# A change to a kernel

A Trainium2 kernel in Tile for eight cores. Each change is traced through the code before it is run; then its result is given, and at the end why.

## The inputs

The reference program's inputs, by name, type and shape, before any split over the cores:

~~~text
L0_attn_a_x: bfloat16 [8, 512, 256]
L0_attn_a_W_q: bfloat16 [256, 256]
L0_attn_a_W_k: bfloat16 [256, 256]
L0_attn_a_W_v: bfloat16 [256, 256]
L0_attn_b_q_w: bfloat16 [16, 64, 256]
L0_attn_b_q_b: bfloat16 [16, 1, 64]
L0_attn_b_k_w: bfloat16 [16, 64, 256]
L0_attn_b_k_b: bfloat16 [16, 1, 64]
L0_attn_b_v_w: bfloat16 [16, 64, 256]
L0_attn_b_v_b: bfloat16 [16, 1, 64]
L0_attn_b_l_w: bfloat16 [256, 1024]
L0_attn_b_l_b: bfloat16 [1, 256]
L0_ffn_W_r: bfloat16 [256, 256]
L0_ffn_W_k: bfloat16 [256, 256]
L0_ffn_W_v: bfloat16 [256, 256]
L0_ffn_mu_r: bfloat16 [256]
L0_ffn_mu_k: bfloat16 [256]
~~~

## The kernel

This version passes the check below.

~~~python
from contextlib import ExitStack
from concourse import bass, mybir
from concourse.masks import make_identity
from concourse.replica_groups import get_dma_mask_from_physical, logical_to_physical_core_id
BF = mybir.dt.bfloat16
F32 = mybir.dt.float32
AF = mybir.ActivationFunctionType
OP = mybir.AluOpType
AX = mybir.AxisListType
ET = mybir.EngineType
CORES = ("core_a", "core_b", "hbm")
L_MIN, L_MAX = 1e-20, 1e30
def input_shard_spec():
    return {"L0_attn_a_x": (CORES, None, None)}
def kernel(tc, ins, outs):
    nc = tc.nc
    out = outs[0]
    x_in = ins["L0_attn_a_x"]
    with tc.sbuf_pool(name="const", bufs=1) as cst, tc.sbuf_pool(name="rot", bufs=3) as rot, \
            tc.psum_pool(name="ps", bufs=1) as ps, tc.sbuf_pool(name="attn", bufs=2) as at, \
            tc.manual_schedule(engines={ET.PE, ET.Activation, ET.DVE, ET.Pool}):
        def bank(shape, dtype, name):
            return ps.tile(shape, dtype, name=name, tag="s", bufs=4)
        def bank2(shape, dtype, name):
            return ps.tile(shape, dtype, name=name, tag="pp", bufs=2)
        pid = nc.sync.partition_id()
        x_sb = cst.tile([128, 4, 256], BF, name="x_sb")
        xr = x_in[0].rearrange("(t p) d -> p t d", p=128)
        nc.sync.dma_start(out=x_sb[:, 0:2, :], in_=xr[:, 0:2, :])
        nc.scalar.dma_start(out=x_sb[:, 2:4, :], in_=xr[:, 2:4, :])
        nat = {}
        def load_nat(key, eng):
            t = cst.tile([128, 2, 256], BF, name="nat_" + key)
            eng.dma_start(out=t[:], in_=ins["L0_attn_a_W_" + key].rearrange("(c p) d -> p c d", p=128))
            nat[key] = t
        load_nat("k", nc.sync)
        load_nat("v", nc.scalar)
        load_nat("q", nc.sync)
        small = cst.tile([20, 128], BF, name="small")
        nc.sync.dma_start(out=small[16:18, :], in_=ins["L0_ffn_mu_r"].rearrange("(c p) -> c p", p=128))
        nc.sync.dma_start(out=small[18:20, :], in_=ins["L0_ffn_mu_k"].rearrange("(c p) -> c p", p=128))
        nc.sync.dma_start(out=small[0:8, :], in_=ins["L0_attn_b_q_b"].rearrange("(c h) o p -> c (h o p)", h=2))
        nc.sync.dma_start(out=small[8:16, :], in_=ins["L0_attn_b_k_b"].rearrange("(c h) o p -> c (h o p)", h=2))
        raw = {}
        for key in ("k", "r", "v"):
            raw[key] = cst.tile([128, 2, 256], BF, name="raw_" + key)
            for dc in range(2):
                nc.sync.dma_start(out=raw[key][:, dc, :], in_=ins["L0_ffn_W_" + key][:, dc * 128 : dc * 128 + 128], transpose=True)
        WB = {k: cst.tile([128, 2, 1024], BF, name="wb_" + k) for k in ("q", "k", "v")}
        for w in ("q", "k", "v"):
            for dc in range(2):
                src = ins["L0_attn_b_%s_w" % w].rearrange("h p d -> (h p) d")
                nc.sync.dma_start(out=WB[w][:, dc, :], in_=src[:, dc * 128 : dc * 128 + 128], transpose=True)
        vb_bc = cst.tile([128, 1024], BF, name="vb_bc")
        lb_bc = cst.tile([128, 256], BF, name="lb_bc")
        nc.sync.dma_start(out=lb_bc[:], in_=ins["L0_attn_b_l_b"].rearrange("o n -> (o n)").partition_broadcast(128))
        nc.sync.dma_start(out=vb_bc[:], in_=ins["L0_attn_b_v_b"].rearrange("h o p -> (o h p)").partition_broadcast(128))
        LWT = cst.tile([128, 8, 256], BF, name="lwt")
        for c in range(8):
            nc.sync.dma_start(out=LWT[:, c, :], in_=ins["L0_attn_b_l_w"][:, c * 128 : c * 128 + 128], transpose=True)
        warm = cst.tile([128, 1], F32, name="warm")
        nhalf = cst.tile([128, 8], F32, name="nhalf")
        nc.vector.memset(nhalf[:], -0.5)
        nc.scalar.activation(out=warm[:], in_=nhalf[:, 0:1], func=AF.Exp)
        zeros = cst.tile([128, 512], BF, name="zeros")
        nc.vector.memset(zeros[:], 0.0)
        ident = cst.tile([128, 128], BF, name="ident")
        make_identity(nc, ident[:])
        accs = [ps.tile([128, 2, 256], F32, name="acc%d" % i) for i in range(2)]
        def acc(t):
            return accs[t // 2][:, t % 2, :]
        def keep_warm(n):
            for _ in range(n):
                nc.tensor.matmul(accs[1][:], lhsT=zeros[:, 0:128], rhs=zeros[:], start=True, stop=True, skip_group_check=True)
        keep_warm(6)
        ones_c = cst.tile([128, 128], BF, name="ones_c")
        nc.gpsimd.memset(ones_c[:], 1.0 / 512.0)
        every = cst.tile([128, 8, 4, 256], BF, name="every")
        x4 = cst.tile([128, 4, 256], BF, name="x4")
        WT = {k: cst.tile([128, 2, 256], BF, name="wt_" + k) for k in ("q", "k", "v", "fk", "fr", "fv", "fk2", "fr2")}
        smallT = cst.tile([128, 20], F32, name="smallT")
        omu = cst.tile([128, 4], F32, name="omu")
        xT2 = cst.tile([128, 2, 513], BF, name="xT2")
        xT4 = cst.tile([128, 2, 513], BF, name="xT4")
        nc.gpsimd.memset(xT2[:, :, 0:1], 0.0)
        nc.gpsimd.memset(xT4[:, :, 0:1], 0.0)
        class LN:
            def __init__(self, src, xT, off, t0, n, tag):
                self.src, self.xT, self.off, self.t0, self.n, self.tag = src, xT, off, t0, n, "%s%d" % (tag, t0)
                self.st = cst.tile([128, n, 6], F32, name="st" + self.tag)
                self.mv = cst.tile([128, n, 2], F32, name="mv" + self.tag)
                self.rs = cst.tile([128, n], F32, name="rs" + self.tag)
                self.ve = cst.tile([128, n], F32, name="ve" + self.tag)
                self.xn = cst.tile([128, n, 256], BF, name="xn" + self.tag)
                self.pt = {}
            def bn(self, src=None):
                for i in range(self.n):
                    a = src(self.t0 + i) if src else self.src[:, self.t0 + i, :]
                    nc.vector.bn_stats(out=self.st[:, i, :], in_=a)
            def pow(self):
                for i in range(self.n):
                    nc.vector.bn_aggr(out=self.mv[:, i, :], in_=self.st[:, i, :])
                nc.vector.tensor_scalar(out=self.ve[:], in0=self.mv[:, :, 1], scalar1=1e-5, scalar2=None, op0=OP.add)
                nc.gpsimd.tensor_tensor(out=self.rs[:], in0=self.ve[:], in1=nhalf[:, 0 : self.n], op=OP.pow)
            def norm(self, i=None, src=None):
                for i in range(self.n) if i is None else [i]:
                    nc.vector.tensor_scalar(
                        out=self.xn[:, i, :], in0=src(self.t0 + i) if src else self.src[:, self.t0 + i, :], scalar1=self.mv[:, i, 0:1], scalar2=self.rs[:, i : i + 1],
                        op0=OP.subtract, op1=OP.mult,
                    )
            def tr(self, i, eng):
                pt = bank([128, 2, 128], BF, "pt" + self.tag)
                for dc in range(2):
                    nc.tensor.transpose(pt[:, dc, :], self.xn[:, i, dc * 128 : dc * 128 + 128], ident[:])
                c = self.off + (self.t0 + i) * 128
                if eng == "v":
                    nc.vector.tensor_copy(out=self.xT[:, :, c : c + 128], in_=pt[:])
                else:
                    nc.scalar.copy(out=self.xT[:, :, c : c + 128], in_=pt[:])
        xT1 = cst.tile([128, 2, 512], BF, name="xT1")
        a0, a1 = LN(x_sb, xT1, 0, 0, 2, "1"), LN(x_sb, xT1, 0, 2, 2, "1")
        for a in (a0, a1):
            a.bn()
            a.pow()
        a0.norm()
        a1.norm()
        for n, key in enumerate(("k", "v", "q")):
            pt = (bank, bank2, bank2)[n]([128, 2, 256], BF, "ptw")
            for ec in range(2):
                for dc in range(2):
                    nc.tensor.transpose(pt[:, dc, ec * 128 : ec * 128 + 128], nat[key][:, ec, dc * 128 : dc * 128 + 128], ident[:])
            nc.scalar.copy(out=WT[key][:], in_=pt[:])
        keep_warm(1)
        a0.tr(0, "s")
        a0.tr(1, "s")
        keep_warm(1)
        a1.tr(0, "v")
        a1.tr(1, "s")
        ss = cst.tile([128, 2, 4], F32, name="ss")
        ssc = cst.tile([128, 2, 4], F32, name="ssc")
        rn = cst.tile([128, 2, 4], F32, name="rn")
        kv = cst.tile([128, 4, 256], BF, name="kv")
        pg = acc(0)
        PR, PQ = {}, {}
        def a_mm(key):
            for p in range(2):
                two = (bank2 if key == "q" else bank)([128, 2, 256], F32, "p" + key)
                PR[key, p] = two
                for i in range(2):
                    t = 2 * p + i
                    for dc in range(2):
                        nc.tensor.matmul(two[:, i, :], lhsT=xT1[:, dc, t * 128 : t * 128 + 128], rhs=WT[key][:, dc, :], start=dc == 0 and i == 0, stop=dc == 1, skip_group_check=True)
                    PQ[key, t] = two[:, i, :]
        vsb = cst.tile([128, 4, 256], BF, name="vsb")
        def a_sq(j, t):
            junk = rot.tile([128, 256], BF, name="junk")
            nc.scalar.activation(out=junk[:], in_=PQ["kq"[j], t], func=AF.Square, accum_out=ss[:, j, t : t + 1])
        def a_pow(j, t):
            nc.vector.tensor_scalar(out=ssc[:, j, t : t + 2], in0=ss[:, j, t : t + 2], scalar1=1e-24, scalar2=None, op0=OP.max)
            nc.gpsimd.tensor_tensor(out=rn[:, j, t : t + 2], in0=ssc[:, j, t : t + 2], in1=nhalf[:, 0:2], op=OP.pow)
        def a_kv(t):
            nc.vector.scalar_tensor_tensor(out=kv[:, t, :], in0=PQ["k", t], scalar=rn[:, 0, t : t + 1], in1=vsb[:, t, :], op0=OP.mult, op1=OP.mult)
            nc.tensor.matmul(pg, lhsT=ones_c[:], rhs=kv[:, t, :], start=t == 0, stop=t == 3)
        def fscale(key, dc, eng=None):
            mu = 2 if key[0] == "k" else 0
            sc = omu[:, mu + dc : mu + dc + 1] if len(key) == 2 else smallT[:, 16 + mu + dc : 17 + mu + dc]
            if eng is None:
                nc.scalar.activation(out=WT["f" + key][:, dc, :], in_=raw[key[0]][:, dc, :], func=AF.Copy, scale=sc)
            else:
                eng.tensor_scalar(out=WT["f" + key][:, dc, :], in0=raw[key[0]][:, dc, :], scalar1=sc, scalar2=None, op0=OP.mult)
        a_mm("k")
        a_mm("v")
        a_mm("q")
        for t in range(4):
            a_sq(0, t)
        a_pow(0, 0)
        nc.vector.tensor_copy(out=vsb[:, 0:2, :], in_=PR["v", 0][:])
        nc.scalar.copy(out=vsb[:, 2:4, :], in_=PR["v", 1][:])
        a_pow(0, 2)
        for t in range(4):
            a_sq(1, t)
        keep_warm(3)
        a_kv(0)
        a_kv(1)
        a_pow(1, 0)
        a_kv(2)
        a_kv(3)
        a_pow(1, 2)
        QS = {}
        for t in range(2):
            QS[t] = rot.tile([128, 256], BF, name="qs", bufs=2)
            nc.vector.tensor_scalar(out=QS[t][:], in0=PQ["q", t], scalar1=rn[:, 1, t : t + 1], scalar2=None, op0=OP.mult)
        pts = bank([128, 20], BF, "pts")
        nc.tensor.transpose(pts[:], small[:], ident[0:20, 0:20])
        gf = cst.tile([128, 256], BF, name="gf")
        nc.scalar.copy(out=gf[:], in_=pg)
        qs2 = cst.tile([128, 256], BF, name="qs2")
        nc.scalar.activation(out=qs2[:], in_=PQ["q", 2], func=AF.Copy, scale=rn[:, 1, 2:3])
        nc.scalar.copy(out=smallT[:], in_=pts[:])
        keep_warm(11)
        x1 = cst.tile([128, 4, 256], BF, name="x1")
        b0, b1 = LN(x1, xT2, 1, 0, 2, "2"), LN(x1, xT2, 1, 2, 2, "2")
        QG = {}
        def x1_mul(t):
            QG[t] = rot.tile([128, 256], BF, name="qg", bufs=4)
            if t in QS:
                nc.vector.tensor_tensor(out=QG[t][:], in0=QS[t][:], in1=gf[:], op=OP.mult)
                return
            nc.vector.scalar_tensor_tensor(out=QG[t][:], in0=PQ["q", t], scalar=rn[:, 1, t : t + 1], in1=gf[:], op0=OP.mult, op1=OP.mult)
        def x1_add(t, eng):
            eng.tensor_tensor(out=x1[:, t, :], in0=QG[t][:], in1=x_sb[:, t, :], op=OP.add)
        x1_mul(0)
        x1_mul(1)
        QG[2] = rot.tile([128, 256], BF, name="qg", bufs=4)
        nc.gpsimd.tensor_tensor(out=QG[2][:], in0=qs2[:], in1=gf[:], op=OP.mult)
        nc.gpsimd.tensor_scalar(out=omu[:], in0=smallT[:, 16:20], scalar1=-1.0, scalar2=1.0, op0=OP.mult, op1=OP.add)
        x1_add(2, nc.gpsimd)
        x1_add(0, nc.vector)
        x1_add(1, nc.vector)
        for key in ("k", "k2", "r"):
            for dc in range(2):
                fscale(key, dc)
        b0.bn()
        b0.pow()
        x1_mul(3)
        nc.vector.bn_stats(out=b1.st[:, 0, :], in_=x1[:, 2, :])
        x1_add(3, nc.vector)
        b0.norm()
        nc.vector.bn_stats(out=b1.st[:, 1, :], in_=x1[:, 3, :])
        fscale("r2", 0, nc.gpsimd)
        b1.pow()
        b1.norm()
        class FFN:
            def __init__(self, src, dst, xT, t0, n, tag):
                self.src, self.dst, self.xT, self.t0, self.n, self.tag = src, dst, xT, t0, n, "%s%d" % (tag, t0)
                self.kact = cst.tile([128, 2, n * 128], BF, name="kact" + self.tag)
                self.rl = cst.tile([128, 2, n * 128], BF, name="rl" + self.tag)
                self.th = cst.tile([128, n, 256], BF, name="th" + self.tag)
                self.y = cst.tile([128, n, 256], BF, name="y" + self.tag)
            def k(self):
                c, w_ = self.t0 * 128, self.n * 128
                for e in range(2):
                    pk = bank([128, w_], F32, "pk" + self.tag)
                    n = 0
                    for w, off in (("fk", 1), ("fk2", 0)):
                        for dc in range(2):
                            nc.tensor.matmul(pk[:], lhsT=WT[w][:, dc, e * 128 : e * 128 + 128], rhs=self.xT[:, dc, off + c : off + c + w_], start=n == 0, stop=n == 3)
                            n += 1
                    nc.scalar.activation(out=self.rl[:, e, :], in_=pk[:], func=AF.Relu)
            def sq(self):
                for e in range(2):
                    nc.vector.tensor_tensor(out=self.kact[:, e, :], in0=self.rl[:, e, :], in1=self.rl[:, e, :], op=OP.mult)
            def r(self):
                pr = bank([128, self.n, 256], F32, "pr" + self.tag)
                for i in range(self.n):
                    c = (self.t0 + i) * 128
                    n = 0
                    for w, off in (("fr", 1), ("fr2", 0)):
                        for dc in range(2):
                            nc.tensor.matmul(pr[:, i, :], lhsT=self.xT[:, dc, off + c : off + c + 128], rhs=WT[w][:, dc, :], start=n == 0 and i == 0, stop=n == 3, skip_group_check=True)
                            n += 1
                nc.scalar.activation(out=self.th[:], in_=pr[:], func=AF.Tanh, scale=0.5)
            def o(self):
                self.po = bank2([128, self.n, 256], F32, "po" + self.tag)
                for i in range(self.n):
                    for e in range(2):
                        nc.tensor.matmul(self.po[:, i, :], lhsT=self.kact[:, e, i * 128 : i * 128 + 128], rhs=WT["fv"][:, e, :], start=e == 0 and i == 0, stop=e == 1, skip_group_check=True)
            def fin1(self, i):
                t = self.t0 + i
                nc.vector.scalar_tensor_tensor(out=self.y[:, i, :], in0=self.th[:, i, :], scalar=1.0, in1=self.po[:, i, :], op0=OP.add, op1=OP.mult)
                nc.vector.tensor_tensor(out=self.dst[:, t, :], in0=self.y[:, i, :], in1=self.src[:, t, :], op=OP.add)
            def fin(self):
                for i in range(self.n):
                    nc.vector.scalar_tensor_tensor(out=self.y[:, i, :], in0=self.th[:, i, :], scalar=1.0, in1=self.po[:, i, :], op0=OP.add, op1=OP.mult)
                for i in range(self.n):
                    t = self.t0 + i
                    nc.vector.tensor_tensor(out=self.dst[:, t, :], in0=self.y[:, i, :], in1=self.src[:, t, :], op=OP.add)
        x2 = cst.tile([128, 4, 256], BF, name="x2")
        f0, f1 = FFN(x1, x2, xT2, 0, 2, "2"), FFN(x1, x2, xT2, 2, 2, "2")
        xT3 = cst.tile([128, 2, 512], BF, name="xT3")
        c0, c1 = LN(x2, xT3, 0, 0, 2, "3"), LN(x2, xT3, 0, 2, 2, "3")
        fscale("r2", 1)
        nc.scalar.mul(out=WT["fv"][:], in_=raw["v"][:], mul=0.5)
        b0.tr(0, "s")
        b0.tr(1, "s")
        keep_warm(1)
        f0.k()
        f0.sq()
        b1.tr(0, "s")
        b1.tr(1, "v")
        f0.r()
        f0.o()
        f0.fin()
        f1.k()
        f1.sq()
        f1.r()
        c0.bn()
        c0.pow()
        f1.o()
        f1.fin()
        c1.bn()
        c1.pow()
        c0.norm()
        c1.norm()
        keep_warm(9)
        c0.tr(0, "s")
        c0.tr(1, "s")
        c1.tr(0, "v")
        c1.tr(1, "s")
        KQ0 = {}
        for w in ("q", "k"):
            KQ0[w] = bank([128, 256], F32, "kq0")
            for dc in range(2):
                nc.tensor.matmul(KQ0[w][:], lhsT=WB[w][:, dc, 0:128], rhs=xT3[:, dc, 0:256], start=dc == 0, stop=dc == 1)
        x3 = cst.tile([128, 4, 256], BF, name="x3")
        vv = cst.tile([128, 8, 4, 128], BF, name="vv")
        x2b = cst.tile([128, 4, 256], BF, name="x2b")
        lsum = cst.tile([128, 8, 4, 2], F32, name="lsum")
        rinv = cst.tile([128, 8, 4, 2], F32, name="rinv")
        QT, KT, E, VS, PC, CT, PV = {}, {}, {}, {}, {}, {}, {}
        def proj(hp, w):
            pp = bank2([128, 512], F32, "pp" + w)
            for dc in range(2):
                nc.tensor.matmul(pp[:], lhsT=WB[w][:, dc, hp * 128 : hp * 128 + 128], rhs=xT3[:, dc, :], start=dc == 0, stop=dc == 1)
            d = at.tile([128, 512], BF, name=w + "T")
            b = hp + (8 if w == "k" else 0)
            nc.vector.tensor_scalar(out=d[:], in0=pp[:], scalar1=smallT[:, b : b + 1], scalar2=None, op0=OP.add)
            (QT if w == "q" else KT)[hp] = d
        def vproj(hp):
            pp = bank2([128, 4, 128], F32, "ppv")
            for t in range(4):
                for dc in range(2):
                    nc.tensor.matmul(pp[:, t, :], lhsT=xT3[:, dc, t * 128 : t * 128 + 128], rhs=WB["v"][:, dc, hp * 128 : hp * 128 + 128], start=dc == 0 and t == 0, stop=dc == 1, skip_group_check=True)
            nc.vector.tensor_tensor(
                out=vv[:, hp], in0=pp[:], in1=vb_bc[:, hp * 128 : hp * 128 + 128].unsqueeze(1).to_broadcast([128, 4, 128]), op=OP.add)
        S = {}
        def scores(g):
            hp, kb = divmod(g, 4)
            for h in range(2):
                s = bank([128, 512], F32, "sc")
                r = slice(h * 64, h * 64 + 64)
                nc.tensor.matmul(s[:], lhsT=KT[hp][r, kb * 128 : kb * 128 + 128], rhs=QT[hp][r, :], start=True, stop=True)
                S[g, h] = s
        def exps(g):
            hp, kb = divmod(g, 4)
            if kb == 0:
                E[hp] = [at.tile([128, 4, 512], BF, name="E%d" % h, bufs=3) for h in range(2)]
                VS[hp] = at.tile([128, 4, 128], BF, name="vs")
            for h in range(2):
                nc.scalar.activation(out=E[hp][h][:, kb, :], in_=S.pop((g, h))[:], func=AF.Exp, scale=0.125, accum_out=lsum[:, hp, kb, h : h + 1])
        def vscale(hp, kbs):
            k0, k1 = kbs
            nc.vector.reciprocal(out=rinv[:, hp, k0:k1, :], in_=lsum[:, hp, k0:k1, :])
            for kb in range(k0, k1):
                nc.gpsimd.tensor_tensor(
                    out=VS[hp][:, kb, :].rearrange("p (h c) -> p h c", h=2),
                    in0=vv[:, hp, kb, :].rearrange("p (h c) -> p h c", h=2),
                    in1=rinv[:, hp, kb, :].unsqueeze(2).to_broadcast([128, 2, 64]),
                    op=OP.mult,
                )
        def av(hp, kbs):
            if kbs[0] == 0:
                PC[hp] = bank2([128, 512], F32, "pc")
            for kb in range(*kbs):
                for h in range(2):
                    nc.tensor.matmul(PC[hp][h * 64 : h * 64 + 64, :], lhsT=VS[hp][:, kb, h * 64 : h * 64 + 64], rhs=E[hp][h][:, kb, :], start=kb == 0, stop=kb == 3)
        def ctx_evac(hp, split=False):
            CT[hp] = at.tile([128, 512], BF, name="cT")
            if split:
                nc.vector.tensor_copy(out=CT[hp][:, 0:256], in_=PC[hp][:, 0:256])
                nc.scalar.copy(out=CT[hp][:, 256:512], in_=PC[hp][:, 256:512])
            else:
                nc.vector.tensor_copy(out=CT[hp][:], in_=PC[hp][:])
        def outp(hp, ts):
            for t in range(*ts):
                nc.tensor.matmul(acc(t), lhsT=CT[hp][:, t * 128 : t * 128 + 128], rhs=LWT[:, hp, :], start=False, stop=hp == 7, skip_group_check=True)
        def first_kq():
            for w, D, b in (("q", QT, 0), ("k", KT, 8)):
                D[0] = at.tile([128, 512], BF, name=w + "T")
                p2 = bank2([128, 256], F32, "kq1")
                for dc in range(2):
                    nc.tensor.matmul(p2[:], lhsT=WB[w][:, dc, 0:128], rhs=xT3[:, dc, 256:512], start=dc == 0, stop=dc == 1)
                nc.scalar.activation(out=D[0][:, 0:256], in_=KQ0[w][:], func=AF.Identity, bias=smallT[:, b : b + 1])
                nc.vector.tensor_scalar(out=D[0][:, 256:512], in0=p2[:], scalar1=smallT[:, b : b + 1], scalar2=None, op0=OP.add)
        first_kq()
        for t in range(4):
            nc.gpsimd.tensor_tensor(out=x2b[:, t, :], in0=x2[:, t, :], in1=lb_bc[:], op=OP.add)
        def residual():
            for t in range(4):
                nc.tensor.matmul(acc(t), lhsT=ident[:], rhs=x2b[:, t, :], start=t % 2 == 0, stop=False, skip_group_check=True)
        ones_1 = cst.tile([128, 1], BF, name="ones_1")
        nc.gpsimd.memset(ones_1[:], 1.0)
        below = cst.tile([128, 64], F32, name="below")
        okay6 = cst.tile([128, 56], BF, name="okay6")
        okay = cst.tile([128, 9], BF, name="okay")
        flag = cst.tile([1, 1], mybir.dt.int32, name="flag")
        sums = lsum[:].rearrange("p a b c -> p (a b c)")
        def in_range(dst, c0, c1):
            nc.vector.tensor_scalar(out=below[:, c0:c1], in0=sums[:, c0:c1], scalar1=L_MAX, scalar2=None, op0=OP.is_le)
            nc.vector.scalar_tensor_tensor(out=dst, in0=sums[:, c0:c1], scalar=L_MIN, in1=below[:, c0:c1], op0=OP.is_ge, op1=OP.mult)
        P7 = []
        def av7(kbs):
            if kbs[0] == 0:
                P7.extend(bank2([128, 256], F32, "pc7") for _ in range(2))
            for kb in range(*kbs):
                for c in range(2):
                    for h in range(2):
                        nc.tensor.matmul(P7[c][h * 64 : h * 64 + 64, :], lhsT=VS[7][:, kb, h * 64 : h * 64 + 64], rhs=E[7][h][:, kb, c * 256 : c * 256 + 256], start=kb == 0, stop=kb == 3)
        pieces = ((0, 0, 128), (1, 0, 128), (2, 0, 128), (3, 0, 64), (3, 64, 128))
        stack = ExitStack()
        scores(0)
        for hp in range(7):
            g = hp * 4
            if hp >= 1:
                vscale(hp - 1, (0, 4))
            exps(g)
            proj(hp + 1, "q")
            scores(g + 1)
            exps(g + 1)
            proj(hp + 1, "k")
            vproj(hp)
            if hp == 1:
                residual()
            if hp >= 2:
                outp(hp - 2, (0, 4))
            scores(g + 2)
            scores(g + 3)
            exps(g + 2)
            exps(g + 3)
            if hp >= 1:
                av(hp - 1, (0, 4))
                ctx_evac(hp - 1)
            if hp == 4:
                cc = stack.enter_context(tc.collective(replica_groups=[list(range(8))], shared_outs=[every[:]], sems=len(pieces)))
            scores(g + 4)
        vscale(6, (0, 4))
        exps(28)
        vproj(7)
        scores(29)
        exps(29)
        in_range(okay6[:], 0, 56)
        nc.vector.tensor_reduce(out=okay[:, 8:9], in_=okay6[:], axis=AX.X, op=OP.min)
        outp(5, (0, 4))
        vscale(7, (0, 1))
        scores(30)
        exps(30)
        av(6, (0, 4))
        ctx_evac(6)
        vscale(7, (1, 2))
        scores(31)
        exps(31)
        outp(6, (0, 4))
        av7((0, 2))
        vscale(7, (2, 3))
        av7((2, 3))
        nc.vector.reciprocal(out=rinv[:, 7, 3:4, :], in_=lsum[:, 7, 3:4, :])
        nc.vector.tensor_tensor(
            out=VS[7][:, 3, :].rearrange("p (h c) -> p h c", h=2),
            in0=vv[:, 7, 3, :].rearrange("p (h c) -> p h c", h=2),
            in1=rinv[:, 7, 3, :].unsqueeze(2).to_broadcast([128, 2, 64]),
            op=OP.mult,
        )
        in_range(okay[:, 0:8], 56, 64)
        av7((3, 4))
        cnt = bank([1, 9], F32, "cnt")
        nc.tensor.matmul(cnt[:], lhsT=ones_1[:], rhs=okay[:], start=True, stop=True)
        CT[7] = at.tile([128, 512], BF, name="cT")
        for c in range(2):
            nc.scalar.copy(out=CT[7][:, c * 256 : c * 256 + 256], in_=P7[c][:])
        nc.vector.tensor_reduce(out=flag[:], in_=cnt[:], axis=AX.X, op=OP.min)
        outp(7, (0, 4))
        fv = nc.values_load(flag[0:1, 0:1])
        with tc.If(fv < 128, preferred_fallthrough_block=False):
            residual()
            fb = {w: cst.tile([128, 512], BF, name="fb_" + w) for w in ("q", "k", "c")}
            fbb = cst.tile([128, 2], F32, name="fbb")
            fe = [cst.tile([128, 4, 512], BF, name="fe%d" % h) for h in range(2)]
            fvs = cst.tile([128, 4, 128], BF, name="fvs")
            fl = cst.tile([128, 4, 2], F32, name="fl")
            fr = cst.tile([128, 4, 2], F32, name="fr")
            mx = cst.tile([128, 1], F32, name="mx")
            nmx = cst.tile([128, 1], F32, name="nmx")
            with tc.For_i(0, 8) as i:
                for n, w in enumerate(("q", "k")):
                    nc.vector.tensor_copy(out=fbb[:, n : n + 1], in_=smallT[:, bass.ds(i + 8 * n, 1)])
                    pp = bank2([128, 512], F32, "fpp")
                    for dc in range(2):
                        nc.tensor.matmul(pp[:], lhsT=WB[w][:, dc, bass.ds(i * 128, 128)], rhs=xT3[:, dc, :], start=dc == 0, stop=dc == 1)
                    nc.vector.tensor_scalar(out=fb[w][:], in0=pp[:], scalar1=fbb[:, n : n + 1], scalar2=None, op0=OP.add)
                for kb in range(4):
                    for h in range(2):
                        sc = bank([128, 512], F32, "fsc")
                        r = slice(h * 64, h * 64 + 64)
                        nc.tensor.matmul(sc[:], lhsT=fb["k"][r, kb * 128 : kb * 128 + 128], rhs=fb["q"][r, :], start=True, stop=True)
                        nc.vector.tensor_reduce(out=mx[:], in_=sc[:], axis=AX.X, op=OP.max)
                        nc.vector.tensor_scalar(out=nmx[:], in0=mx[:], scalar1=-0.125, scalar2=None, op0=OP.mult)
                        nc.scalar.activation(out=fe[h][:, kb, :], in_=sc[:], func=AF.Exp, scale=0.125, bias=nmx[:], accum_out=fl[:, kb, h : h + 1])
                nc.vector.reciprocal(out=fr[:], in_=fl[:])
                for kb in range(4):
                    nc.vector.tensor_tensor(
                        out=fvs[:, kb, :].rearrange("p (h c) -> p h c", h=2),
                        in0=vv[:, bass.ds(i, 1), kb, :].rearrange("p o (h c) -> p (o h) c", h=2),
                        in1=fr[:, kb, :].unsqueeze(2).to_broadcast([128, 2, 64]),
                        op=OP.mult,
                    )
                pc = bank2([128, 512], F32, "fpc")
                for kb in range(4):
                    for h in range(2):
                        nc.tensor.matmul(pc[h * 64 : h * 64 + 64, :], lhsT=fvs[:, kb, h * 64 : h * 64 + 64], rhs=fe[h][:, kb, :], start=kb == 0, stop=kb == 3)
                nc.vector.tensor_copy(out=fb["c"][:], in_=pc[:])
                for t in range(4):
                    nc.tensor.matmul(acc(t), lhsT=fb["c"][:, t * 128 : t * 128 + 128], rhs=LWT[:, bass.ds(i, 1), :].rearrange("p o d -> p (o d)"), start=False, stop=False, skip_group_check=True)
        spare = bank([128, 512], F32, "spare")
        def keep_warm_tail(n):
            for _ in range(n):
                nc.tensor.matmul(spare[:], lhsT=zeros[:, 0:128], rhs=zeros[:], start=True, stop=True, skip_group_check=True)
        units = ((0, 1), (1, 1), (2, 1), (3, 1))
        d = [LN(x3, xT4, 1, t0, n, "4") for t0, n in units]
        g = [FFN(x3, x4, xT4, t0, n, "4") for t0, n in units]
        keep_warm_tail(4)
        nc.scalar.copy(out=x3[:, 2:4, :], in_=accs[1][:])
        d[0].bn(acc)
        d[0].pow()
        d[1].bn(acc)
        for t in range(2):
            nc.scalar.copy(out=x3[:, t, :], in_=acc(t))
        d[1].pow()
        d[0].norm()
        d[0].tr(0, "s")
        keep_warm_tail(1)
        g[0].k()
        d[2].bn()
        d[1].norm()
        d[1].tr(0, "s")
        d[2].pow()
        d[3].bn()
        d[3].pow()
        g[0].sq()
        g[0].r()
        d[2].norm()
        d[3].norm()
        g[0].o()
        g[0].fin()
        g[1].k()
        d[2].tr(0, "s")
        g[1].r()
        g[1].sq()
        g[1].o()
        g[1].fin()
        g[2].k()
        d[3].tr(0, "s")
        g[2].r()
        g[2].sq()
        g[2].o()
        g[2].fin()
        g[3].k()
        g[3].r()
        g[3].sq()
        g[3].o()
        g[3].fin()
        for arm in tc.SwitchCoreId([ET.Pool], n=128):
            rank = arm.logical % 8
            base = arm.logical - rank
            here = arm.pa.phys
            root = logical_to_physical_core_id(base, 0)
            if rank == 0:
                cc.wait_entry_barrier(synchronizes=[every[:]])
                for j, (t, p0, p1) in enumerate(pieces):
                    total = 0
                    for r in range(1, 8):
                        total += bin(get_dma_mask_from_physical(logical_to_physical_core_id(base + r, 0), root)).count("1")
                    cc.wait_inc(cc.sems[j], total, acquire=[every[p0:p1, :, t, :]])
            else:
                for j, (t, p0, p1) in enumerate(pieces):
                    cc.remote_dma(
                        every[p0:p1, rank, t, :], x4[p0:p1, t, :],
                        remote_sem=cc.sems[j], pid=root % 8, routing_id=arm.pa.rid,
                        dma_engine_mask=get_dma_mask_from_physical(here, root))
        with tc.If(pid == 0, preferred_fallthrough_block=True):
            for j, (t, p0, p1) in enumerate(pieces):
                rows = slice(t * 128 + p0, t * 128 + p1)
                if p0 == 0:
                    nc.sync.dma_start(out=out[0, t * 128 : t * 128 + 128, :], in_=x4[:, t, :])
                nc.sync.dma_start(out=out[1:8, rows, :].rearrange("b p d -> p b d"), in_=every[p0:p1, 1:8, t, :])
        stack.close()
~~~

## The check

Each version is built for the chip and then run in the instruction-level simulator with its race detector on. The run must end, and the outputs must be finite and agree with the reference within bounds. A version can fail by a data race, a semaphore race, a deadlock, NaN or inf, wrong values, a read of memory that it has not written, or a refusal by the build. The simulator fills memory that was never written with NaN and refuses most reads of bytes that still belong to an earlier tile. Tile gives a tile its slot at its first write; tiles of one tag take their slots in the order in which the code first writes them, while other ready work may be reordered; a deadlock over slots is found when the kernel is built.

## Change 1, to the kernel above

~~~diff
--- before.py
+++ after.py
@@ -469,6 +469,22 @@
             nc.scalar.copy(out=CT[7][:, c * 256 : c * 256 + 256], in_=P7[c][:])
         nc.vector.tensor_reduce(out=flag[:], in_=cnt[:], axis=AX.X, op=OP.min)
         outp(7, (0, 4))
+        spare = bank([128, 512], F32, "spare")
+        def keep_warm_tail(n):
+            for _ in range(n):
+                nc.tensor.matmul(spare[:], lhsT=zeros[:, 0:128], rhs=zeros[:], start=True, stop=True, skip_group_check=True)
+        units = ((0, 1), (1, 1), (2, 1), (3, 1))
+        d = [LN(x3, xT4, 1, t0, n, "4") for t0, n in units]
+        g = [FFN(x3, x4, xT4, t0, n, "4") for t0, n in units]
+        def ln_start():
+            nc.scalar.copy(out=x3[:, 2:4, :], in_=accs[1][:])
+            d[0].bn(acc)
+            d[0].pow()
+            d[1].bn(acc)
+            for t in range(2):
+                nc.scalar.copy(out=x3[:, t, :], in_=acc(t))
+        keep_warm_tail(2)
+        ln_start()
         fv = nc.values_load(flag[0:1, 0:1])
         with tc.If(fv < 128, preferred_fallthrough_block=False):
             residual()
@@ -510,22 +526,10 @@
                 nc.vector.tensor_copy(out=fb["c"][:], in_=pc[:])
                 for t in range(4):
                     nc.tensor.matmul(acc(t), lhsT=fb["c"][:, t * 128 : t * 128 + 128], rhs=LWT[:, bass.ds(i, 1), :].rearrange("p o d -> p (o d)"), start=False, stop=False, skip_group_check=True)
-        spare = bank([128, 512], F32, "spare")
-        def keep_warm_tail(n):
-            for _ in range(n):
-                nc.tensor.matmul(spare[:], lhsT=zeros[:, 0:128], rhs=zeros[:], start=True, stop=True, skip_group_check=True)
-        units = ((0, 1), (1, 1), (2, 1), (3, 1))
-        d = [LN(x3, xT4, 1, t0, n, "4") for t0, n in units]
-        g = [FFN(x3, x4, xT4, t0, n, "4") for t0, n in units]
-        keep_warm_tail(4)
-        nc.scalar.copy(out=x3[:, 2:4, :], in_=accs[1][:])
-        d[0].bn(acc)
-        d[0].pow()
-        d[1].bn(acc)
-        for t in range(2):
-            nc.scalar.copy(out=x3[:, t, :], in_=acc(t))
+            ln_start()
+        keep_warm_tail(2)
+        d[0].norm()
         d[1].pow()
-        d[0].norm()
         d[0].tr(0, "s")
         keep_warm_tail(1)
         g[0].k()
~~~

### Trace

1. The diff, hunk by hunk.
 - Hunk 1 moves `spare` (PSUM tag "s", 4 slots), `keep_warm_tail`, `units`, `d` and `g` to just after `outp(7, (0, 4))`. It wraps the first LN instructions in `ln_start()`: ACT copies of `accs` into `x3`, DVE statistics, and `d[0].pow()` on DVE and Pool. It issues `keep_warm_tail(2)` and `ln_start()` before `values_load`.
 - Hunk 2 removes those lines after the `If` and adds `ln_start()` at the end of the `If` body, after the `For_i`. `keep_warm_tail(2)` follows the `If`, and `d[0].norm()` now precedes `d[1].pow()`.

2. Names. `LN(x3, xT4, 1, t0, n, "4")` needs `x3`, made before `first_kq`, and `xT4`, whose column 0 is cleared early. `FFN(x3, x4, ...)` needs `x4`, made early. The loop variable `g = hp * 4` is overwritten sooner, but its last use is in the hp loop. `scores(g)` and `exps(g)` use their own parameter. The `If` body uses names such as `i, n, w, dc, kb, h, r, sc, t, pc`, and rebinds neither `d` nor `g`. `proj` has a local `d`. Nothing is shadowed wrongly.

3. Is `accs` complete when the early `ln_start` reads it? `residual()` at hp 1 opens each bank with `start=t % 2 == 0`, so tiles 0 and 2 clear banks 0 and 1, while tiles 1 and 3 find their bits clear and overwrite. `outp` then runs for hp 0..4 in the loop at hp 2..6, followed by `outp(5)`, `outp(6)` and `outp(7)`. The last has `stop=hp == 7`. The early reads come after it in the code, so they depend on its matmuls. Normal data are complete here.

4. Bank collisions. ACT reads `accs[1]` while DVE runs `bn_stats` on `acc(0)` and `acc(1)`, both in `accs[0]`: different banks. ACT then copies `acc(0)` and `acc(1)`, the bank that DVE is reading. The Trainium skill's PSUM page says that such a pair of reads in one bank and quadrant is an error. Tile's bank tracking serializes any two engines on one bank within a tensor, so a wait is generated. The warming matmuls write `spare`, a separate bank. This closes.

5. The fallback rewrites `accs`. Can `residual()` inside the `If` overwrite a bank before the early copies have finished? It is a PE write after DVE and ACT reads of the same tiles. Tile records those accesses and orders the write after the reads. The same holds in the other direction: the last `acc(t)` matmul of the loop precedes the inner `ln_start()`, which stands after the `For_i` and not within it. Its reads see all eight trips' additions, as the removed lines after the `If` did.

6. Is every early result that the fallback makes stale computed again? The early pass writes `x3` tiles 2, 3, 0 and 1, `d[0].st`, `d[0].mv`, `d[0].ve`, `d[0].rs` and `d[1].st`. The inner call is the same function, so it rewrites all of them. `d[1].pow()`, `d[2].bn()`, `d[3].bn()` and every `norm` stand after the `If`. No stale value remains. If the branch is not taken, the early values are the ones used, and all are written.

7. The swap of `d[0].norm()` and `d[1].pow()`. `norm` with no `src` reads `x3[:, 0, :]`, `mv` and `rs` of `d[0]`, written by ACT, DVE and Pool before. `d[1].pow()` touches only `d[1]` tiles and the constant `nhalf`. `d[1].norm()` still comes after it. `d[0].tr(0, "s")` reads `xn` after the norm. Independent, so the swap is harmless.

8. Slots of tag "s". The last writers are scores(30) with two tiles, scores(31) with two, then `cnt`, then `spare`. `exps(30)` frees two slots before `cnt` and `spare` need them, and it does not depend on either. So `spare` gets a slot before the branch. Its last write is now `keep_warm_tail(1)` after the `If`, so it stays live over the whole fallback.

9. Does that starve `fsc`? Each loop trip makes 4 × 2 = 8 `fsc` tiles. With `spare` holding one slot, three are left. Trip 0: tiles 0, 1 and 2 take the free slots; tile 3 needs tile 0 released, which follows its `tensor_reduce` and its Exp. Those wait for nothing later on PE. Tiles 4 to 7 behave alike, and so do trips 3 and 7. The suspicion is a strict ring: then tile 3 would want the slot of `spare`, whose release lies behind the `If`, and that would be a cycle. Tile's scheduler is described as allocating from a free pool of slots, so the released slot of tile 0 serves. The closure rests on that allocator description; no printed line holds a tile of this tag over so many later ones.

10. Eight tiles over three slots do not divide evenly. Every `fsc` tile is dead at the end of the body, and the loop's back edge is a full barrier by default. The tag "pp" already has three tiles per trip (`fpp`, `fpp`, `fpc`) on two slots, so an uneven count has no special role. `P7` is consumed by the `CT[7]` copies before the branch, leaving "pp" free.

11. After the `If`, `keep_warm_tail(2)` writes `spare` with `start=True`; nothing reads it. Then `d[0].tr` takes another "s" slot, and `keep_warm_tail(1)` ends `spare`. The two `pk` tiles and the next `pt` follow with four slots in circulation. No cycle.

12. Pool inside the `If`. `d[0].pow()` adds a Pool `tensor_tensor` with `OP.pow` on SBUF tiles `ve` and `nhalf`: no PSUM operand, which the GPSIMD rule demands. `values_load` names no engine subset in the printed line, so nothing shown excludes Pool from the branch. Its waits are made by Tile. The collective's entry wait, sends and `wait_inc` calls are later and unchanged; `x4` is still written only by `fin`.

13. `flag` is reduced on DVE before `ln_start`, and `cnt` before it on PE. The early LN work only delays the register load; it neither feeds the flag nor depends on it. No circular wait.

14. Weighing. No missing producer, stale result or illegal operand was found. The riskiest new access is the `spare` bank held live over the `fsc` allocations; it closes through slot allocation from a free pool, with three slots enough for tiles released one by one. The stale-LN risk closes through `ln_start()` at the end of the `If`. A pass is forecast, with a slot deadlock at build as the leftover risk.

Verdict before the run: it passes the check (chance of passing: 80 in 100).

### Result

The version deadlocked.

~~~text
concourse.bass_interp.DeadlockException: Deadlock detected!
Tile fsc_1221 (needed by I-1183, BassTileConditionalBlock from kernel.py::489) is waiting for a slot of tag 's' of pool 'ps' (bufs=4); only 1 of that tag's slots is held (by spare_1129), but this control-flow block can't start until as many are free as its body uses.
If the tiles on a line above must be live at the same time, raise bufs= for their tag or give some of them another tag.
Core 0, ins I-1288, InstMatmult from kernel.py::475 deadlocked waiting for instruction I-1183, BassTileConditionalBlock from kernel.py::489 to start in instruction I-1288
Core 0, ins I-1289, InstMatmult from kernel.py::475 deadlocked waiting for instruction I-1288, InstMatmult from kernel.py::475 to start in instruction I-1289
Core 0, ins I-1290, InstTensorScalarPtr from kernel.py::107 deadlocked waiting for instruction I-1282, InstBNStatsAggregate from kernel.py::102 to complete in instruction I-1290
Core 0, ins I-1290, InstTensorScalarPtr from kernel.py::107 deadlocked waiting for instruction I-1286, InstTensorCopy from kernel.py::485 to complete in instruction I-1290
Core 0, ins I-1290, InstTensorScalarPtr from kernel.py::107 deadlocked waiting for instruction I-1284, InstTensorTensor from kernel.py::104 to complete in instruction I-1290
Core 0, ins I-1290, InstTensorScalarPtr from kernel.py::107 deadlocked waiting for instruction I-1183, BassTileConditionalBlock from kernel.py::489 to start in instruction I-1290
Core 0, ins I-1291, InstBNStatsAggregate from kernel.py::102 deadlocked waiting for instruction I-1285, InstBNStats from kernel.py::99 to complete in instruction I-1291
Core 0, ins I-1291, InstBNStatsAggregate from kernel.py::102 deadlocked waiting for instruction I-1290, InstTensorScalarPtr from kernel.py::107 to start in instruction I-1291
[cut]
~~~

## Trying a fix

The message says `fsc_1221`, needed by conditional block I-1183 (line 489), waits for a slot of tag "s", one of whose four slots is held by `spare_1129`. The block starts only when as many slots are free as its body uses, here evidently all four: eight `fsc` tiles per trip. The change moved `spare` before the `If`, while `keep_warm_tail(2)` and `keep_warm_tail(1)` still write it afterwards. Those matmuls, I-1288 and I-1289 (line 475), wait behind I-1183, which waits for their tile's release: a cycle. Step 9's slot-by-slot reuse cannot help a block reserved whole. The list is cut. The repair is to end `spare` before the block. A fresh tile after it does so without a ninth bank: "s", "pp" and `accs` already fill 4 + 2 + 2.

~~~diff
--- before.py
+++ after.py
@@ -528,4 +528,5 @@
                     nc.tensor.matmul(acc(t), lhsT=fb["c"][:, t * 128 : t * 128 + 128], rhs=LWT[:, bass.ds(i, 1), :].rearrange("p o d -> p (o d)"), start=False, stop=False, skip_group_check=True)
             ln_start()
+        spare = bank([128, 512], F32, "spare")
         keep_warm_tail(2)
         d[0].norm()
~~~

`keep_warm_tail` looks `spare` up when called, so the first tile ends with the two early matmuls and the later calls write the second. `cnt`, the score tiles and the two `P7` tiles are also finished before the branch, so four "s" and two "pp" slots can be free. `ln_start()` allocates no PSUM. No memory is added. The leftover risk is a second fault hidden by the deadlock, such as Pool work inside the branch or the early `accs` reads; a pass is likely. Chance of passing: 88 in 100.

The patched version passed the check.

The run confirms that ending the first `spare` before the `If` and making a second after it removes the deadlock; the patched version was not run on a chip. The patch cures the fault. It gives up no part of the change: the early `ln_start()`, its repeat in the body and all the warming matmuls stay. The result does not show whether the check took the fallback branch. No other printed place needs the mend.

## Why change 1 failed

The rule that decides the case comes from the message: as it puts it, this conditional block can't start until as many slots of tag "s" are free as its body uses, here capped at the four of `bufs`. The branch need not be taken for this, since the block is one scheduling unit. Before the change, `spare` was made only after the `If`, so no tile of tag "s" was in use both before and after the block.

On a chip. The build stops while the instructions are being ordered, so no program exists and nothing reaches a chip.

The trace in hindsight. Step 9 went wrong. It named the right pair, `spare` and `fsc`, then closed it with "Tile's scheduler is described as allocating from a free pool of slots, so the released slot of tile 0 serves". That assumes that tiles inside the body compete for slots one by one against tiles outside. The description of Tile says that an `If` schedules everything inside as a discrete unit. That hint should have led to counting what the whole body needs at its start: eight `fsc` tiles per trip on a four-slot tag, so up to four, against three free. The exact reservation rule comes only from the message.

Step 8 had already recorded that `spare` "stays live over the whole fallback", which is half of the cycle. Step 10's reasoning about the back edge and uneven counts did not bear on the block's start. Step 11's "No cycle" is false for the version as changed: the matmuls it lists after the `If` are the other half. Step 14 rested its pass on step 9, though it did keep a slot deadlock as the leftover risk. In the patched version no tile of tag "s" spans the block, so the question of step 9 does not arise.

To carry over. When a change makes a tile that the body does not use live across a control-flow block such as a `tc.If`, by writing it before the block and writing or reading it after, count the slots of its tag that the body uses, capped at `bufs`, and check that this many are free without the tile that spans the block. Releases inside the body do not help the block to start.
